# A change to a kernel

A Trainium2 kernel in Tile for eight cores. Each change is traced through the code before it is run; then its result is given, and at the end why.

## The inputs

From the reference program:

~~~python
kernel_name = 'mk_macaron_d1_jaxref_r2_a0cfcf'
_drawn_inputs = setup_float32
def setup_float32(seed: int=0):
    np.random.seed(seed)
    _w = jnp.asarray
    def _L0_attn_setup():
        import jax, jax.numpy as jnp
        import numpy as np
        import math
        B, T, E = (1, 1024, 512)
        H = 16
        D = E // H
        L = 64
        key = jax.random.key(0)
        ks = jax.random.split(key, 7)
        s = lambda fan: 1.0 / math.sqrt(fan)
        return {'hidden_states': jax.random.normal(ks[0], (B, T, E), dtype=jnp.float32), 'Wq': jax.random.normal(ks[1], (E, E), dtype=jnp.float32) * s(E), 'Wk_down': jax.random.normal(ks[2], (L, E), dtype=jnp.float32) * s(E), 'Wv_down': jax.random.normal(ks[3], (L, E), dtype=jnp.float32) * s(E), 'q_to_latent': jax.random.normal(ks[4], (H, D, L), dtype=jnp.float32) * s(D), 'v_up': jax.random.normal(ks[5], (H, L, D), dtype=jnp.float32) * s(L), 'Wout': jax.random.normal(ks[6], (E, E), dtype=jnp.float32) * s(E)}
    _L0_attn_in = _L0_attn_setup()
    def _L0_ffn_setup():
        import jax, jax.numpy as jnp
        import numpy as np
        CAPACITY_RATIO = 0.75
        key = jax.random.key(0)
        k1, k2, k3 = jax.random.split(key, 3)
        B, L, D = (4, 4096, 512)
        x = jax.random.normal(k1, (B, L, D), dtype=jnp.float32)
        w_router = jax.random.normal(k2, (D,), dtype=jnp.float32) * 0.02
        w_block = jax.random.normal(k3, (D, D), dtype=jnp.float32) * 0.02
        return {'x': x, 'w_router': w_router, 'w_block': w_block}
    _L0_ffn_in = _L0_ffn_setup()
    _d = {'L0_attn_hidden_states': _L0_attn_in['hidden_states'], 'L0_attn_Wq': _L0_attn_in['Wq'], 'L0_attn_Wk_down': _L0_attn_in['Wk_down'], 'L0_attn_Wv_down': _L0_attn_in['Wv_down'], 'L0_attn_q_to_latent': _L0_attn_in['q_to_latent'], 'L0_attn_v_up': _L0_attn_in['v_up'], 'L0_attn_Wout': _L0_attn_in['Wout'], 'L0_ffn_w_router': _L0_ffn_in['w_router'], 'L0_ffn_w_block': _L0_ffn_in['w_block']}
    _x0 = _d['L0_attn_hidden_states']
    _d['L0_attn_hidden_states'] = jax.random.normal(jax.random.fold_in(jax.random.key(0), 1), (8, 1024, 512), dtype=_x0.dtype)
    del _x0
    return _d
def setup_float32(seed=0):
    import zlib
    import numpy as np
    out = dict(_drawn_inputs(seed))
    spreads = {}
    factors = {}
    for name, (base, spread) in spreads.items():
        noise = np.random.default_rng([zlib.crc32(name.encode()), seed]).standard_normal(out[name].shape)
        drawn = base * np.exp(spread * noise) if base else spread * noise
        out[name] = jnp.asarray(drawn.astype(out[name].dtype))
    for name, factor in factors.items():
        out[name] = (out[name] * factor).astype(out[name].dtype)
    return out
def setup_inputs():
    return {k: jnp.asarray(v).astype(jnp.bfloat16) for k, v in setup_float32(0).items()}
~~~

## The kernel

This version passes the check below. Lines that stand in the diff are not repeated here, as marked.

~~~python
from concourse import bass, mybir
from concourse.libnrt import PhysicalAddress, get_dma_mask_from_physical, logical_to_physical_core_id
F = mybir.dt.float32
B = mybir.dt.bfloat16
AF = mybir.ActivationFunctionType
# ... lines 6 to 11 stand in the diff
EPS = 1e-5
def input_shard_spec():
    return {"L0_attn_hidden_states": (("core_a", "core_b", "hbm"), None, None)}
def kernel(tc, ins, outs):
    nc = tc.nc
    V, S, G, PE, SP = nc.vector, nc.scalar, nc.gpsimd, nc.tensor, nc.sync
    x_d = ins["L0_attn_hidden_states"]
    out = outs[0]
    pid = nc.partition_id()
    with tc.tile_pool(name="cst", bufs=1) as cst:
        wk_cm = tc.tile_pool(name="wk", bufs=2, reuse_waits="tile")
        wk = wk_cm.__enter__()
        psM_cm = tc.tile_pool(name="psM", bufs=1, space=PSUM, reuse_waits="tile")
        psM = psM_cm.__enter__()
        psS_cm = tc.tile_pool(name="psS", bufs=5, space=PSUM, reuse_waits="tile")
        ps = psS_cm.__enter__()
        su_cm = tc.tile_pool(name="su", bufs=1, reuse_waits="tile")
        su = su_cm.__enter__()
        x_sb = [su.tile([128, 2, E], B, name=f"x{i}") for i in range(4)]
        for i in range(4):
            SP.dma_start(out=x_sb[i][:], in_=x_d[0, i * 256:(i + 1) * 256, :].rearrange("(a p) d -> p a d", p=128))
        wb = su.tile([128, KT_, E], B, name="wb")
        SP.dma_start(out=wb[:], in_=ins["L0_ffn_w_block"][:, :].rearrange("(k p) e -> p k e", p=128))
        wq = su.tile([128, 4, E], B, name="wq")
        SP.dma_start(out=wq[:], in_=ins["L0_attn_Wq"][:, :].rearrange("(a p) e -> p a e", p=128))
        wo = su.tile([128, 4, E], B, name="wo")
        SP.dma_start(out=wo[:], in_=ins["L0_attn_Wout"][:, :].rearrange("(a p) e -> p a e", p=128))
        wcol = cst.tile([128, KT_, 2], B, name="wcol")
        S.dma_start(out=wcol[:, :, 0], in_=ins["L0_ffn_w_router"][:].rearrange("(k p) -> p k", p=128))
        G.memset(wcol[:, :, 1], 1.0)
        wl = su.tile([128, E], B, name="wl")
        S.dma_start(out=wl[0:64, :], in_=ins["L0_attn_Wk_down"][:, :])
        S.dma_start(out=wl[64:128, :], in_=ins["L0_attn_Wv_down"][:, :])
        q2l = su.tile([128, 4, L], B, name="q2l")
# ... lines 46 to 51 stand in the diff
        G.affine_select(out=ident[:], in_=ones[:], compare_op=ALU.is_equal, fill=0.0, base=0, pattern=[[-1, 128]], channel_multiplier=1)
        identf = cst.tile([128, 128], F, name="identf")
# ... lines 54 to 65 stand in the diff
        q2lT = cst.tile([64, 512], B, name="q2lT")
        woT = cst.tile([128, 4, E], B, name="woT")
        x1 = [cst.tile([128, E], F, name=f"x1_{i}") for i in range(NT)]
        s1 = cst.tile([128, NT], F, name="s1")
        s2 = cst.tile([128, NT], F, name="s2")
        Kc = [cst.tile([128, 4, CW], B, name=f"K{c}") for c in range(NCH)]
        Qc = [cst.tile([128, 4, CW], B, name=f"Q{c}") for c in range(NCH)]
        Vt = [cst.tile([128, H, 33], B, name=f"V{i}") for i in range(NT)]
        for i in range(NT):
            G.memset(Vt[i][:, :, 32:33], 1.0)
        yu = [cst.tile([128, 2, E], F, name=f"yu{c}") for c in range(NCH)]
        dl = [cst.tile([128, 2, E], B, name=f"dl{c}") for c in range(NCH)]
        recs = cst.tile([128, NCH, 4, 2, 4], F, name="recs")
        def broadcast_scores(pool, wkp, s_col, tag):
            srow = wkp.tile([128, T], F, name=f"srow{tag}", tag="srow", bufs=1)
            for h in range(2):
                rp = pool.tile([128, 512], F, name=f"rowp{tag}{h}", tag="s")
                for i in range(4):
                    ii = h * 4 + i
                    PE.matmul(rp[:, i * 128:(i + 1) * 128], lhsT=s_col[:, ii:ii + 1].to_broadcast([128, 128]), rhs=identf[:], start=True, stop=True)
                if h == 0:
# ... lines 87 to 174 stand in the diff
                for k in range(KT_):
                    PE.transpose(tp[:, a, k, :], x_sb[i2][:, a, k * 128:(k + 1) * 128], ident[:])
            t = su.tile([128, 2, KT_, 128], B, name=f"xT{i2}")
            S.copy(out=t[:], in_=tp[:])
# ... lines 179 to 219 stand in the diff
            for k in range(KT_):
                PE.matmul(hp[:], lhsT=xT[i // 2][:, i % 2, k, :], rhs=wc[:, k, :], start=(k == 0), stop=(k == KT_ - 1))
            g = su.tile([128, E], B, name=f"g1_{i}", tag="g1", bufs=8)
            S.activation(out=g[:], in_=hp[:], func=AF.Gelu_apprx_tanh, scale=rstd1[:, i:i + 1])
# ... lines 224 to 230 stand in the diff
            V.tensor_scalar(out=a1[:], in0=cnt[:], scalar1=KSEL - 0.5, scalar2=0.5, op0=ALU.is_lt, op1=ALU.mult)
# ... lines 232 to 268 stand in the diff
                diag = [(q, c, j) for j in range(4)]
# ... lines 270 to 387 stand in the diff
        tl_ = tl_cm.__enter__()
# ... lines 389 to 397 stand in the diff
                    V.scalar_tensor_tensor(out=mine[c][:, a, :], in0=dl[c][:, a, :], scalar=sel[:, a:a + 1], in1=yu[c][:, a, :], op0=ALU.mult, op1=ALU.add)
        with tc.collective(replica_groups=[list(range(8))], shared_outs=[e[:] for e in every], sems=NCH) as cc:
            for arm in tc.SwitchCoreId([mybir.EngineType.Pool, mybir.EngineType.SP], n=128):
                rank = arm.logical % 8
                root = arm.logical - rank
                dst = logical_to_physical_core_id(root, arm.node_id_4)
                pa = PhysicalAddress.from_phys(dst, node_id=arm.node_id_4)
                if rank != 0:
                    mask = get_dma_mask_from_physical(arm.pa.phys, dst)
                    for c in range(NCH):
                        cc.remote_dma(every[c][:, rank, :, :].rearrange("p a d -> p (a d)"), mine[c][:].rearrange("p a d -> p (a d)"),
                                      remote_sem=cc.sems[c], pid=pa.pnc, routing_id=pa.rid, dma_engine_mask=mask)
                else:
                    cc.wait_entry_barrier(synchronizes=[e[:] for e in every])
                    n = sum(bin(get_dma_mask_from_physical(logical_to_physical_core_id(root + r, arm.node_id_4), dst)).count("1") for r in range(1, 8))
                    for c in range(NCH):
                        SP.dma_start(out=out[0, c * 256:(c + 1) * 256, :].rearrange("(a p) d -> p a d", p=128), in_=mine[c][:])
                    for c in range(NCH):
                        cc.wait_inc(cc.sems[c], n, acquire=[every[c][:]])
                        for r in range(1, 8):
                            SP.dma_start(out=out[r, c * 256:(c + 1) * 256, :].rearrange("(a p) d -> p a d", p=128), in_=every[c][:, r, :, :])
        tl_cm.__exit__(None, None, None)
~~~

## The check

Each version is built for the chip and then run in the instruction-level simulator with its race detector on. The run must end, and the outputs must be finite and agree with the reference within bounds. A version can fail by a data race, a semaphore race, a deadlock, NaN or inf, wrong values, a read of memory that it has not written, or a refusal by the build. The simulator fills memory that was never written with NaN and refuses most reads of bytes that still belong to an earlier tile. Tile gives a tile its slot at its first write; tiles of one tag take their slots in the order in which the code first writes them, while other ready work may be reordered; a deadlock over slots is found when the kernel is built.

## Change 1, to the kernel above

~~~diff
--- before.py
+++ after.py
@@ -6,6 +6,7 @@
 ALU = mybir.AluOpType
 AX = mybir.AxisListType
 PSUM = bass.MemoryType.PSUM
+ET = mybir.EngineType
 T, E, H, D, L = 1024, 512, 16, 32, 64
 NT, KT_, NCH, CW = 8, 4, 4, 256
 KSEL = 768
@@ -46,6 +47,8 @@
         S.dma_start(out=q2l[:], in_=ins["L0_attn_q_to_latent"][:, :, :].rearrange("h d l -> (h d) l").rearrange("(a p) l -> p a l", p=128))
         vup = cst.tile([128, H, D], B, name="vup")
         S.dma_start(out=vup[64:128, :, :], in_=ins["L0_attn_v_up"][:, :, :].rearrange("h l d -> l h d"))
+        mhalf = cst.tile([128, 8], F, name="mhalf")
+        V.memset(mhalf[:], -0.5)
         ones = cst.tile([128, 128], B, name="ones")
         V.memset(ones[:], 1.0)
         ident = cst.tile([128, 128], B, name="ident")
@@ -54,12 +57,10 @@
         G.tensor_copy(out=identf[:], in_=ident[:])
         onem = cst.tile([128, 128], B, name="onem")
         V.memset(onem[:], 1.0 / E)
-        ut = cst.tile([128, 128], B, name="ut")
-        G.affine_select(out=ut[:], in_=ones[:], compare_op=ALU.is_gt, fill=0.0, base=0, pattern=[[1, 128]], channel_multiplier=-1)
-        mhalf = cst.tile([128, 8], F, name="mhalf")
-        V.memset(mhalf[:], -0.5)
         dum = cst.tile([128, 1], F, name="dum")
         S.activation(out=dum[:], in_=mhalf[:, 0:1], func=AF.Gelu_apprx_tanh)
+        ms_cm = tc.manual_schedule(engines={ET.PE, ET.Activation, ET.DVE, ET.Pool})
+        ms_cm.__enter__()
         wc = cst.tile([128, KT_, E], B, name="wc")
         wqT = cst.tile([128, KT_, E], B, name="wqT")
         wlT = cst.tile([128, KT_, 128], B, name="wlT")
@@ -87,88 +88,105 @@
                     V.tensor_copy(out=srow[:, :512], in_=rp[:])
                 else:
                     S.copy(out=srow[:, 512:], in_=rp[:])
-            eq = wkp.tile([128, NT, 128], B, name=f"eq{tag}", tag="eq", bufs=1)
-            for i in range(NT):
-                V.tensor_scalar(out=eq[:, i, :], in0=srow[:, i * 128:(i + 1) * 128], scalar1=s_col[:, i:i + 1], scalar2=None, op0=ALU.is_equal)
-            G.affine_select(out=eq[:], in_=eq[:], compare_op=ALU.is_gt, fill=0.0, base=0, pattern=[[0, NT], [1, 128]], channel_multiplier=-1)
-            return srow, eq
-        def rank_cols(pool, ptag, wkp, s_col, srow, eq, c, tag):
-            g = wkp.tile([128, NT, CW], B, name=f"G{tag}{c}", tag="G", bufs=4)
+            return srow
+        def rank_eq(wkp, s_col, srow, c, tag):
+            eq = wkp.tile([128, 2, 128], B, name=f"eq{tag}{c}", tag="eq", bufs=2)
+            for a in range(2):
+                i = 2 * c + a
+                V.tensor_scalar(out=eq[:, a, :], in0=srow[:, i * 128:(i + 1) * 128], scalar1=s_col[:, i:i + 1], scalar2=None, op0=ALU.is_equal)
+            G.affine_select(out=eq[:], in_=eq[:], compare_op=ALU.is_gt, fill=0.0, base=0, pattern=[[0, 2], [1, 128]], channel_multiplier=-1)
+            return eq
+        def rank_g(g, s_col, srow, c, Js):
             o = c * CW
-            for J in range(NT):
+            for J in Js:
                 w = min(max((J + 1) * 128 - o, 0), CW)
                 if w > 0:
                     V.tensor_scalar(out=g[:, J, :w], in0=srow[:, o:o + w], scalar1=s_col[:, J:J + 1], scalar2=None, op0=ALU.is_lt)
                 if w < CW:
                     V.tensor_scalar(out=g[:, J, w:], in0=srow[:, o + w:o + CW], scalar1=s_col[:, J:J + 1], scalar2=None, op0=ALU.is_le)
-            cnt = pool.tile([128, 2], F, name=f"cnt{tag}{c}", tag=ptag, **({"bufs": 2} if ptag == "ms" else {}))
+        def rank_cnt(cnt, g, eq):
             for a in range(2):
                 for J in range(NT):
                     PE.matmul(cnt[:, a:a + 1], lhsT=g[:, J, a * 128:(a + 1) * 128], rhs=ones[:, 0:1], start=(J == 0), stop=False)
-                PE.matmul(cnt[:, a:a + 1], lhsT=eq[:, 2 * c + a, :], rhs=ones[:, 0:1], start=False, stop=True)
-            return cnt
-        def stats(tiles, tag):
-            mvv = wk.tile([128, 2, 2], F, name=f"mv{tag}", tag="mv")
-            for j in range(2):
-                st = wk.tile([128, 6], F, name=f"st{tag}_{j}", tag="st", bufs=4)
-                V.bn_stats(out=st[:], in_=tiles[j])
-                V.bn_aggr(out=mvv[:, j, :], in_=st[:])
+                PE.matmul(cnt[:, a:a + 1], lhsT=eq[:, a, :], rhs=ones[:, 0:1], start=False, stop=True)
+        def evict(act, out, in_):
+            if act:
+                S.copy(out=out, in_=in_)
+            else:
+                V.tensor_copy(out=out, in_=in_)
+        def stats1(st2, tile_ap, j, tag):
+            st = wk.tile([128, 6], F, name=f"st{tag}_{j}", tag="st", bufs=4)
+            V.bn_stats(out=st[:], in_=tile_ap)
+            V.bn_aggr(out=st2[:, j, :], in_=st[:])
+        def rstd_of(mvv, tag):
             ve = wk.tile([128, 2], F, name=f"ve{tag}", tag="ve")
             V.tensor_scalar(out=ve[:], in0=mvv[:, :, 1], scalar1=EPS, scalar2=None, op0=ALU.add)
             rs = wk.tile([128, 2], F, name=f"rs{tag}", tag="rs")
             G.tensor_tensor(out=rs[:], in0=ve[:], in1=mhalf[:, 0:2], op=ALU.pow)
-            return mvv, rs
-        def transposed(src, tag):
+            return rs
+        def transposed(src, tag, act=False):
             tp = psM.tile([128, 2, KT_, 128], B, name=f"tp{tag}", tag="ms", bufs=2)
+            t = wk.tile([128, KT_, 2, 128], B, name=f"xt{tag}", tag="xt")
             for a in range(2):
                 for k in range(KT_):
                     PE.transpose(tp[:, a, k, :], src[:, a, k * 128:(k + 1) * 128], ident[:])
-            t = wk.tile([128, KT_, 2, 128], B, name=f"xt{tag}", tag="xt")
-            V.tensor_copy(out=t[:].rearrange("p k a c -> p a k c"), in_=tp[:])
+                evict(act, t[:, :, a, :], tp[:, a, :, :])
+                yield 512
             return t
-        def qkv(c):
-            mv_, rs = stats([x1[2 * c + j][:] for j in range(2)], f"l{c}")
+        def qkv(c, act=False):
+            mv_ = wk.tile([128, 2, 2], F, name=f"mvl{c}", tag="mv")
+            for j in range(2):
+                stats1(mv_, x1[2 * c + j][:], j, f"l{c}")
+            rs = rstd_of(mv_, f"l{c}")
+            yield 0
             xa = wk.tile([128, 2, E], B, name=f"xa{c}", tag="xa", bufs=2)
             for j in range(2):
                 V.tensor_scalar(out=xa[:, j, :], in0=x1[2 * c + j][:], scalar1=mv_[:, j, 0:1], scalar2=rs[:, j:j + 1], op0=ALU.subtract, op1=ALU.mult)
-            yield
-            xt = transposed(xa, f"a{c}")
-            yield
+            yield 0
+            xt = yield from transposed(xa, f"a{c}", act)
             lp = psM.tile([128, CW], F, name=f"lp{c}", tag="ms", bufs=2)
             for k in range(KT_):
                 PE.matmul(lp[:], lhsT=wlT[:, k, :], rhs=xt[:, k, :, :].rearrange("p a b -> p (a b)"), start=(k == 0), stop=(k == KT_ - 1))
             lat = wk.tile([128, CW], B, name=f"lat{c}", tag="lat")
             V.tensor_copy(out=lat[:], in_=lp[:])
-            yield
+            yield 1024
             for hq in range(2):
                 qp = psM.tile([128, 2, CW], F, name=f"qp{c}{hq}", tag="ms", bufs=2)
                 for a in range(2):
                     q = hq * 2 + a
                     for k in range(KT_):
                         PE.matmul(qp[:, a, :], lhsT=wqT[:, k, q * 128:(q + 1) * 128], rhs=xt[:, k, :, :].rearrange("p a b -> p (a b)"), start=(k == 0), stop=(k == KT_ - 1))
-                V.tensor_copy(out=Qc[c][:, 2 * hq:2 * hq + 2, :], in_=qp[:])
-                yield
+                    if a == 1:
+                        V.tensor_copy(out=Qc[c][:, 2 * hq:2 * hq + 2, :], in_=qp[:])
+                    yield 1024
                 kp = psM.tile([128, 2, CW], F, name=f"kp{c}{hq}", tag="ms", bufs=2)
                 for a in range(2):
                     q = hq * 2 + a
                     PE.matmul(kp[:, a, :], lhsT=q2lT[:, q * 128:(q + 1) * 128], rhs=lat[0:64, :], start=True, stop=True)
-                V.tensor_copy(out=Kc[c][:, 2 * hq:2 * hq + 2, :], in_=kp[:])
-                yield
+                evict(act, Kc[c][:, 2 * hq:2 * hq + 2, :], kp[:])
+                yield 256
             for j in range(2):
                 vp = psM.tile([128, E], F, name=f"vp{c}{j}", tag="ms", bufs=2)
                 PE.matmul(vp[:], lhsT=lat[64:128, j * 128:(j + 1) * 128], rhs=vup[64:128, :, :].rearrange("p h d -> p (h d)"), start=True, stop=True)
-                V.tensor_copy(out=Vt[2 * c + j][:, :, 0:32], in_=vp[:].rearrange("p (h d) -> p h d", d=32))
-                yield
+                evict(act, Vt[2 * c + j][:, :, 0:32], vp[:].rearrange("p (h d) -> p h d", d=32))
+                yield 256
         def run(gen):
             for _ in gen:
                 pass
+        NBN = 6
         wu = ps.tile([128, 512], F, name="wu", tag="s")
-        for r in range(24):
+        for r in range(30):
             PE.matmul(wu[:, 0:128], lhsT=ones[:], rhs=ones[:], start=True, stop=True)
         mv = cst.tile([128, NT, 2], F, name="mv1")
         ssq = cst.tile([128, NT], F, name="ssq")
+        ve1 = su.tile([128, NT], F, name="ve1")
+        rstd1 = cst.tile([128, NT], F, name="rstd1")
         scp = psM.tile([128, NT, 2], F, name="scp", tag="cx")
         xT = []
+        def score_mm(i2):
+            for a in range(2):
+                for k in range(KT_):
+                    PE.matmul(scp[:, i2 * 2 + a, :], lhsT=xT[i2][:, a, k, :], rhs=wcol[:, k, :], start=(k == 0), stop=(k == KT_ - 1))
         for i2 in range(4):
             tp = ps.tile([128, 2, KT_, 128], B, name=f"xtp{i2}", tag="s")
             for a in range(2):
@@ -179,41 +197,47 @@
             xT.append(t)
             for a in range(2):
                 i = i2 * 2 + a
-                if i2 < 2:
+                if i < NBN:
                     st = su.tile([128, 6], F, name=f"st1_{i}", tag="st", bufs=4)
                     V.bn_stats(out=st[:], in_=x_sb[i2][:, a, :])
                     V.bn_aggr(out=mv[:, i, :], in_=st[:])
-                else:
-                    jk = su.tile([128, E], B, name=f"jk{i}", tag="jk", bufs=2)
-                    S.activation(out=jk[:], in_=x_sb[i2][:, a, :], func=AF.Square, accum_out=ssq[:, i:i + 1])
-                for k in range(KT_):
-                    PE.matmul(scp[:, i, :], lhsT=t[:, a, k, :], rhs=wcol[:, k, :], start=(k == 0), stop=(k == KT_ - 1))
+            if i2 >= 1:
+                score_mm(i2 - 1)
+        for i in range(NBN, NT):
+            jk = su.tile([128, E], B, name=f"jk{i}", tag="jk", bufs=2)
+            S.activation(out=jk[:], in_=x_sb[i // 2][:, i % 2, :], func=AF.Square, accum_out=ssq[:, i:i + 1])
+        V.tensor_scalar(out=ve1[:, 0:NBN], in0=mv[:, 0:NBN, 1], scalar1=EPS, scalar2=None, op0=ALU.add)
+        G.tensor_tensor(out=rstd1[:, 0:NBN], in0=ve1[:, 0:NBN], in1=mhalf[:, 0:NBN], op=ALU.pow)
+        score_mm(3)
         swp = psM.tile([128, 1], F, name="swp", tag="ms", bufs=2)
         for k in range(KT_):
             PE.matmul(swp[:], lhsT=wcol[:, k, 0:1].to_broadcast([128, 128]), rhs=ones[:, 0:1], start=(k == 0), stop=(k == KT_ - 1))
         sumw = cst.tile([128, 1], F, name="sumw")
-        V.tensor_copy(out=sumw[:], in_=swp[:])
+        V.tensor_scalar(out=mv[:, NBN:, 0], in0=scp[:, NBN:, 1], scalar1=1.0 / E, scalar2=None, op0=ALU.mult)
+        V.tensor_tensor(out=mv[:, NBN:, 1], in0=mv[:, NBN:, 0], in1=mv[:, NBN:, 0], op=ALU.mult)
+        V.scalar_tensor_tensor(out=ve1[:, NBN:], in0=ssq[:, NBN:], scalar=1.0 / E, in1=mv[:, NBN:, 1], op0=ALU.mult, op1=ALU.subtract)
+        V.tensor_scalar(out=ve1[:, NBN:], in0=ve1[:, NBN:], scalar1=0.0, scalar2=EPS, op0=ALU.max, op1=ALU.add)
+        G.tensor_tensor(out=rstd1[:, NBN:], in0=ve1[:, NBN:], in1=mhalf[:, NBN:], op=ALU.pow)
         cm = ps.tile([128, E], F, name="cm", tag="s")
         for k in range(KT_):
             PE.matmul(cm[:], lhsT=onem[:], rhs=wb[:, k, :], start=(k == 0), stop=(k == KT_ - 1))
         cms = su.tile([128, E], B, name="cms")
         S.copy(out=cms[:], in_=cm[:])
-        for k in range(KT_):
-            (G if k < 2 else V).tensor_tensor(out=wc[:, k, :], in0=wb[:, k, :], in1=cms[:], op=ALU.subtract)
         tmp = su.tile([128, NT], F, name="tmp1", tag="tmp")
-        rstd1 = cst.tile([128, NT], F, name="rstd1")
-        ve1 = su.tile([128, NT], F, name="ve1")
-        V.tensor_scalar(out=ve1[:, 0:4], in0=mv[:, 0:4, 1], scalar1=EPS, scalar2=None, op0=ALU.add)
-        G.tensor_tensor(out=rstd1[:, 0:4], in0=ve1[:, 0:4], in1=mhalf[:, 0:4], op=ALU.pow)
-        V.tensor_scalar(out=mv[:, 4:8, 0], in0=scp[:, 4:8, 1], scalar1=1.0 / E, scalar2=None, op0=ALU.mult)
-        V.tensor_tensor(out=mv[:, 4:8, 1], in0=mv[:, 4:8, 0], in1=mv[:, 4:8, 0], op=ALU.mult)
-        V.scalar_tensor_tensor(out=ve1[:, 4:8], in0=ssq[:, 4:8], scalar=1.0 / E, in1=mv[:, 4:8, 1], op0=ALU.mult, op1=ALU.subtract)
-        V.tensor_scalar(out=ve1[:, 4:8], in0=ve1[:, 4:8], scalar1=0.0, scalar2=EPS, op0=ALU.max, op1=ALU.add)
-        G.tensor_tensor(out=rstd1[:, 4:8], in0=ve1[:, 4:8], in1=mhalf[:, 4:8], op=ALU.pow)
+        V.tensor_copy(out=sumw[:], in_=swp[:])
         V.tensor_scalar(out=tmp[:], in0=mv[:, :, 0], scalar1=sumw[:, 0:1], scalar2=None, op0=ALU.mult)
         V.tensor_tensor(out=tmp[:], in0=scp[:, :, 0], in1=tmp[:], op=ALU.subtract)
         V.tensor_tensor(out=s1[:], in0=tmp[:], in1=rstd1[:], op=ALU.mult)
-        srow, eq = broadcast_scores(ps, su, s1, "a")
+        for k in range(KT_):
+            (G if k < 2 else V).tensor_tensor(out=wc[:, k, :], in0=wb[:, k, :], in1=cms[:], op=ALU.subtract)
+        def wtrans(dst, srcs, parts=128):
+            tq = ps.tile([parts, E], B, name="tw", tag="s")
+            for a in range(4):
+                PE.transpose(tq[:, a * 128:(a + 1) * 128], srcs[a], ident[:])
+            S.copy(out=dst, in_=tq[:])
+        wtrans(wlT[:].rearrange("p a b -> p (a b)"), [wl[:, k * 128:(k + 1) * 128] for k in range(4)])
+        wtrans(q2lT[:], [q2l[:, a, :] for a in range(4)], 64)
+        srow = broadcast_scores(ps, su, s1, "a")
         gel = {}
         def ffn1_gelu(i):
             hp = ps.tile([128, E], F, name=f"h1_{i}", tag="s")
@@ -224,7 +248,14 @@
             gel[i] = g
         def ffn1_out(c):
             sl = slice(2 * c, 2 * c + 2)
-            cnt = rank_cols(ps, "s", su, s1, srow, eq, c, "a")
+            eq = rank_eq(su, s1, srow, c, "a")
+            g = su.tile([128, NT, CW], B, name=f"Ga{c}", tag="G", bufs=2)
+            rank_g(g, s1, srow, c, range(4))
+            yield 0
+            rank_g(g, s1, srow, c, range(4, 8))
+            yield 0
+            cnt = psM.tile([128, 2], F, name=f"cnta{c}", tag="ms", bufs=2)
+            rank_cnt(cnt, g, eq)
             a1 = su.tile([128, 2], F, name=f"a1{c}")
             c1 = su.tile([128, 2], F, name=f"c1{c}")
             c0 = su.tile([128, 2], F, name=f"c0{c}")
@@ -232,37 +263,145 @@
             V.scalar_tensor_tensor(out=c1[:], in0=a1[:], scalar=0.5, in1=rstd1[:, sl], op0=ALU.subtract, op1=ALU.mult)
             V.tensor_tensor(out=c0[:], in0=c1[:], in1=mv[:, sl, 0], op=ALU.mult)
             V.tensor_scalar(out=c1[:], in0=c1[:], scalar1=-1.0, scalar2=1.0, op0=ALU.mult, op1=ALU.add)
+            ys = []
             for a in range(2):
                 i = 2 * c + a
                 y = su.tile([128, E], F, name=f"y1_{i}", tag="y1", bufs=2)
-                G.tensor_scalar(out=y[:], in0=x_sb[c][:, a, :], scalar1=c1[:, a:a + 1], scalar2=c0[:, a:a + 1], op0=ALU.mult, op1=ALU.add)
-                V.scalar_tensor_tensor(out=x1[i][:], in0=gel[i][:], scalar=a1[:, a:a + 1], in1=y[:], op0=ALU.mult, op1=ALU.add)
+                (V if c == 0 else G).tensor_scalar(out=y[:], in0=x_sb[c][:, a, :], scalar1=c1[:, a:a + 1], scalar2=c0[:, a:a + 1], op0=ALU.mult, op1=ALU.add)
+                ys.append(y)
+            yield 36
+            for a in range(2):
+                i = 2 * c + a
+                V.scalar_tensor_tensor(out=x1[i][:], in0=gel[i][:], scalar=a1[:, a:a + 1], in1=ys[a][:], op0=ALU.mult, op1=ALU.add)
+            yield 0
         ffn1_gelu(0)
         ffn1_gelu(1)
-        def wtrans(dst, srcs, parts=128):
-            tq = ps.tile([parts, E], B, name="tw", tag="s")
-            for a in range(4):
-                PE.transpose(tq[:, a * 128:(a + 1) * 128], srcs[a], ident[:])
-            S.copy(out=dst, in_=tq[:])
-        wtrans(wlT[:].rearrange("p a b -> p (a b)"), [wl[:, k * 128:(k + 1) * 128] for k in range(4)])
-        wtrans(q2lT[:], [q2l[:, a, :] for a in range(4)], 64)
         for k in range(KT_):
             wtrans(wqT[:, k, :], [wq[:, a, k * 128:(k + 1) * 128] for a in range(4)])
-        ffn1_out(0)
-        run(qkv(0))
-        for i in range(2, NT):
-            ffn1_gelu(i)
-        for c in range(1, 4):
-            ffn1_out(c)
+        run(ffn1_out(0))
+        ffn1_gelu(2)
+        ffn1_gelu(3)
+        f1 = ffn1_out(1)
+        q0 = qkv(0, True)
+        next(q0)
+        next(q0)
+        next(f1)
+        next(f1)
+        ffn1_gelu(4)
+        ffn1_gelu(5)
+        next(q0)
+        next(q0)
+        next(f1)
+        ffn1_gelu(6)
+        next(q0)
+        ffn1_gelu(7)
         for q in range(4):
             wtrans(woT[:, q, :], [wo[:, a, q * 128:(q + 1) * 128] for a in range(4)])
-        su_cm.__exit__(None, None, None)
+        run(q0)
         psS_cm.__exit__(None, None, None)
         psL_cm = tc.tile_pool(name="psL", bufs=1, space=PSUM, reuse_waits="tile")
         psL = psL_cm.__enter__()
         ctxn = {}
-        slots = [0]
-        def attention(c):
+        cxt = {}
+        def post(c):
+            ct = yield from transposed(ctxn[c], f"c{c}")
+            x2 = wk.tile([128, 2, E], F, name=f"x2_{c}", tag="x2", bufs=2)
+            mv_ = wk.tile([128, 2, 2], F, name=f"mvf{c}", tag="mv")
+            for j in range(2):
+                op = psM.tile([128, E], F, name=f"op{c}{j}", tag="ms", bufs=2)
+                for q in range(4):
+                    PE.matmul(op[:], lhsT=ct[:, q, j, :], rhs=woT[:, q, :], start=(q == 0), stop=(q == 3))
+                V.tensor_tensor(out=x2[:, j, :], in0=op[:], in1=x1[2 * c + j][:], op=ALU.add)
+                yield 2048
+            for j in range(2):
+                stats1(mv_, x2[:, j, :], j, f"f{c}")
+            rs = rstd_of(mv_, f"f{c}")
+            yield 0
+            rh = wk.tile([128, 2], F, name=f"rh{c}", tag="rh")
+            V.tensor_scalar(out=rh[:], in0=rs[:], scalar1=0.5, scalar2=None, op0=ALU.mult)
+            xn = wk.tile([128, 2, E], B, name=f"xn{c}", tag="xn", bufs=2)
+            for j in range(2):
+                V.tensor_scalar(out=xn[:, j, :], in0=x2[:, j, :], scalar1=mv_[:, j, 0:1], scalar2=rh[:, j:j + 1], op0=ALU.subtract, op1=ALU.mult)
+            yield 0
+            xt = yield from transposed(xn, f"b{c}")
+            sp_ = psM.tile([128, 2, 2], F, name=f"sp{c}", tag="ms", bufs=2)
+            for j in range(2):
+                for k in range(KT_):
+                    PE.matmul(sp_[:, j, :], lhsT=xt[:, k, j, :], rhs=wcol[:, k, :], start=(k == 0), stop=(k == KT_ - 1))
+            V.tensor_copy(out=s2[:, 2 * c:2 * c + 2], in_=sp_[:, :, 0])
+            yield 16
+            hq = wk.tile([128, 2, E], B, name=f"hq{c}", tag="hq")
+            u = wk.tile([128, 2, E], B, name=f"u{c}", tag="u")
+            for j in range(2):
+                hp = psM.tile([128, E], F, name=f"h2_{c}{j}", tag="ms", bufs=2)
+                for k in range(KT_):
+                    PE.matmul(hp[:], lhsT=xt[:, k, j, :], rhs=wc[:, k, :], start=(k == 0), stop=(k == KT_ - 1))
+                V.tensor_scalar(out=hq[:, j, :], in0=hp[:], scalar1=0.5, scalar2=None, op0=ALU.mult)
+                G.tensor_tensor(out=u[:, j, :], in0=hq[:, j, :], in1=hq[:, j, :], op=ALU.mult)
+                yield 2048
+            yield 0
+            V.tensor_scalar(out=u[:], in0=u[:], scalar1=64 * 0.044715 * 0.7978845608, scalar2=4 * 0.7978845608, op0=ALU.mult, op1=ALU.add)
+            V.tensor_tensor(out=u[:], in0=u[:], in1=hq[:], op=ALU.mult)
+            G.tensor_tensor(out=yu[c][:, 0, :], in0=x2[:, 0, :], in1=xn[:, 0, :], op=ALU.add)
+            yield 0
+            S.activation(out=u[:], in_=u[:], func=AF.Tanh)
+            G.tensor_tensor(out=yu[c][:, 1, :], in0=x2[:, 1, :], in1=xn[:, 1, :], op=ALU.add)
+            yield 0
+            V.scalar_tensor_tensor(out=u[:], in0=u[:], scalar=1.0, in1=hq[:], op0=ALU.add, op1=ALU.mult)
+            yield 0
+            V.tensor_tensor(out=dl[c][:], in0=u[:], in1=xn[:], op=ALU.subtract)
+            yield 0
+        def logits(c, g, cap, dummy):
+            diag = g[0][1] == c
+            w = 384 if diag else 512
+            lg = psL.tile([128, cap, 512], F, name=f"lg{c}", tag=f"lg{cap}", bufs=1)
+            if dummy:
+                PE.matmul(lg[:, 0, :dummy], lhsT=ones[:], rhs=wc[:, 0, :dummy], start=True, stop=True)
+            for b in range(2):
+                for u, (q, sp, j) in enumerate(g):
+                    n = 128 if (diag and b) else CW
+                    PE.matmul(lg[:, u, b * CW:b * CW + n], lhsT=Kc[sp][32 * j:32 * j + 32, q, b * 128:(b + 1) * 128],
+                              rhs=Qc[c][32 * j:32 * j + 32, q, CW - n:CW], start=True, stop=True)
+            p = wk.tile([128, cap, 512], B, name=f"p{c}", tag=f"p{cap}", bufs=3)
+            n = len(g)
+            S.activation(out=p[:, :n, :w], in_=lg[:, :n, :w], func=AF.Exp, scale=0.125)
+            if diag:
+                v = p[:, :n, :].rearrange("p n (b w) -> p n b w", w=256)[:, :, :, 0:128]
+                G.affine_select(out=v, in_=v, pattern=[[0, n], [0, 2], [1, 128]], compare_op=ALU.is_ge, fill=0.0, base=0, channel_multiplier=-1)
+            return p
+        left = {}
+        def av(c, g, p):
+            diag = g[0][1] == c
+            if c not in ctxn:
+                ctxn[c] = wk.tile([128, 2, E], B, name=f"cn{c}", tag="cn", bufs=3)
+            for q in dict.fromkeys(un[0] for un in g):
+                us = [(u, sp, j) for u, (q_, sp, j) in enumerate(g) if q_ == q]
+                first = (c, q) not in cxt
+                if first:
+                    cxt[c, q] = psM.tile([128, 2, 4, 33], F, name=f"cx{c}_{q}", tag="cx", bufs=1)
+                    left[c, q] = 4 * (c + 1)
+                cx = cxt[c, q]
+                for b in range(2):
+                    for u, sp, j in us:
+                        for tt in range(2):
+                            if diag and b and not tt:
+                                continue
+                            o = b * CW + (0 if (diag and b) else tt * 128)
+                            PE.matmul(cx[:, tt, j, :], lhsT=p[:, u, o:o + 128], rhs=Vt[2 * sp + b][:, 4 * q + j, :],
+                                      start=first, stop=True, skip_group_check=True)
+                            first = False
+                left[c, q] -= len(us)
+                if left[c, q] == 0:
+                    V.reciprocal(out=recs[:, c, q, :, :], in_=cx[:, :, :, 32])
+                    V.tensor_tensor(out=ctxn[c][:, :, q * 128:(q + 1) * 128].rearrange("p a (j d) -> p a j d", d=32), in0=cx[:, :, :, 0:32],
+                                    in1=recs[:, c, q, :, :].unsqueeze(3).to_broadcast([128, 2, 4, 32]), op=ALU.mult)
+        import itertools
+        fills = [itertools.chain(f1, qkv(1, True)), itertools.chain(ffn1_out(2), qkv(2)), itertools.chain(ffn1_out(3), qkv(3), post(0)), itertools.chain(post(1), post(2))]
+        nfs = [1 + 14, 4 + 14, 4 + 14 + 15, 30]
+        slot = 0
+        pend = []
+        spent = 0
+        for c in range(NCH):
             units = []
             for q in range(4):
                 full = [(q, sp, j) for sp in range(c) for j in range(4)]
@@ -270,118 +409,31 @@
                 units += (full + diag) if q % 2 == 0 else (diag + full)
             groups, i = [], 0
             while i < len(units):
-                cap = 3 if slots[0] % 2 == 0 else 2
-                slots[0] += 1
+                cap = 3 if (slot + len(groups)) % 2 == 0 else 2
                 g = [units[i]]
                 i += 1
                 while i < len(units) and len(g) < cap and (units[i][1] == c) == (g[0][1] == c):
                     g.append(units[i])
                     i += 1
                 groups.append((g, cap))
-            left = {q: 4 * (c + 1) for q in range(4)}
-            cxt = {}
-            cn = wk.tile([128, 2, E], B, name=f"cn{c}", tag="cn", bufs=2)
-            ctxn[c] = cn
-            def logits(g, cap):
-                diag = g[0][1] == c
-                w = 384 if diag else 512
-                lg = psL.tile([128, cap, 512], F, name=f"lg{c}", tag=f"lg{cap}", bufs=1)
-                for b in range(2):
-                    for u, (q, sp, j) in enumerate(g):
-                        n = 128 if (diag and b) else CW
-                        PE.matmul(lg[:, u, b * CW:b * CW + n], lhsT=Kc[sp][32 * j:32 * j + 32, q, b * 128:(b + 1) * 128],
-                                  rhs=Qc[c][32 * j:32 * j + 32, q, CW - n:CW], start=True, stop=True)
-                p = wk.tile([128, cap, 512], B, name=f"p{c}", tag=f"p{cap}", bufs=3)
-                n = len(g)
-                S.activation(out=p[:, :n, :w], in_=lg[:, :n, :w], func=AF.Exp, scale=0.125)
-                if diag:
-                    v = p[:, :n, :].rearrange("p n (b w) -> p n b w", w=256)[:, :, :, 0:128]
-                    G.affine_select(out=v, in_=v, pattern=[[0, n], [0, 2], [1, 128]], compare_op=ALU.is_ge, fill=0.0, base=0, channel_multiplier=-1)
-                return p
-            def av(g, p):
-                diag = g[0][1] == c
-                for b in range(2):
-                    for u, (q, sp, j) in enumerate(g):
-                        for tt in range(2):
-                            if diag and b and not tt:
-                                continue
-                            first = q not in cxt
-                            if first:
-                                cxt[q] = psM.tile([128, 2, 4, 33], F, name=f"cx{c}_{q}", tag="cx", bufs=1)
-                            o = b * CW + (0 if (diag and b) else tt * 128)
-                            PE.matmul(cxt[q][:, tt, j, :], lhsT=p[:, u, o:o + 128], rhs=Vt[2 * sp + b][:, 4 * q + j, :],
-                                      start=first, stop=True, skip_group_check=True)
-                for (q, sp, j) in g:
-                    left[q] -= 1
-                    if left[q] == 0:
-                        V.reciprocal(out=recs[:, c, q, :, :], in_=cxt[q][:, :, :, 32])
-                        V.tensor_tensor(out=cn[:, :, q * 128:(q + 1) * 128].rearrange("p a (j d) -> p a j d", d=32), in0=cxt[q][:, :, :, 0:32],
-                                        in1=recs[:, c, q, :, :].unsqueeze(3).to_broadcast([128, 2, 4, 32]), op=ALU.mult)
-            pend = []
-            for g, cap in groups:
-                pend.append((g, logits(g, cap)))
-                yield len(groups)
+            done = 0
+            for k, (g, cap) in enumerate(groups):
+                p = logits(c, g, cap, 512 if spent < 700 else 0)
+                pend.append((c, g, p))
+                spent = 0
+                while done < nfs[c] and done < (k + 1) * nfs[c] / (0.92 * len(groups)):
+                    spent += next(fills[c], 0)
+                    done += 1
                 if len(pend) > 2:
                     av(*pend.pop(0))
-            for pp in pend:
-                av(*pp)
-        def post(c):
-            ct = transposed(ctxn[c], f"c{c}")
-            yield
-            x2 = wk.tile([128, 2, E], F, name=f"x2_{c}", tag="x2", bufs=2)
-            for j in range(2):
-                op = psM.tile([128, E], F, name=f"op{c}{j}", tag="ms", bufs=2)
-                for q in range(4):
-                    PE.matmul(op[:], lhsT=ct[:, q, j, :], rhs=woT[:, q, :], start=(q == 0), stop=(q == 3))
-                V.tensor_tensor(out=x2[:, j, :], in0=op[:], in1=x1[2 * c + j][:], op=ALU.add)
-                yield
-            mv_, rs = stats([x2[:, j, :] for j in range(2)], f"f{c}")
-            yield
-            rh = wk.tile([128, 2], F, name=f"rh{c}", tag="rh")
-            V.tensor_scalar(out=rh[:], in0=rs[:], scalar1=0.5, scalar2=None, op0=ALU.mult)
-            xn = wk.tile([128, 2, E], B, name=f"xn{c}", tag="xn", bufs=2)
-            for j in range(2):
-                V.tensor_scalar(out=xn[:, j, :], in0=x2[:, j, :], scalar1=mv_[:, j, 0:1], scalar2=rh[:, j:j + 1], op0=ALU.subtract, op1=ALU.mult)
-            yield
-            G.tensor_tensor(out=yu[c][:], in0=x2[:], in1=xn[:], op=ALU.add)
-            xt = transposed(xn, f"b{c}")
-            yield
-            sp_ = psM.tile([128, 2, 2], F, name=f"sp{c}", tag="ms", bufs=2)
-            for j in range(2):
-                for k in range(KT_):
-                    PE.matmul(sp_[:, j, :], lhsT=xt[:, k, j, :], rhs=wcol[:, k, :], start=(k == 0), stop=(k == KT_ - 1))
-            V.tensor_copy(out=s2[:, 2 * c:2 * c + 2], in_=sp_[:, :, 0])
-            yield
-            hq = wk.tile([128, 2, E], B, name=f"hq{c}", tag="hq")
-            for j in range(2):
-                hp = psM.tile([128, E], F, name=f"h2_{c}{j}", tag="ms", bufs=2)
-                for k in range(KT_):
-                    PE.matmul(hp[:], lhsT=xt[:, k, j, :], rhs=wc[:, k, :], start=(k == 0), stop=(k == KT_ - 1))
-                V.tensor_scalar(out=hq[:, j, :], in0=hp[:], scalar1=0.5, scalar2=None, op0=ALU.mult)
-                yield
-            u = wk.tile([128, 2, E], B, name=f"u{c}", tag="u")
-            G.tensor_tensor(out=u[:], in0=hq[:], in1=hq[:], op=ALU.mult)
-            yield
-            V.tensor_scalar(out=u[:], in0=u[:], scalar1=64 * 0.044715 * 0.7978845608, scalar2=4 * 0.7978845608, op0=ALU.mult, op1=ALU.add)
-            V.tensor_tensor(out=u[:], in0=u[:], in1=hq[:], op=ALU.mult)
-            yield
-            S.activation(out=u[:], in_=u[:], func=AF.Tanh)
-            yield
-            V.scalar_tensor_tensor(out=u[:], in0=u[:], scalar=1.0, in1=hq[:], op0=ALU.add, op1=ALU.mult)
-            V.tensor_tensor(out=dl[c][:], in0=u[:], in1=xn[:], op=ALU.subtract)
-            yield
-        import itertools
-        for c in range(NCH):
-            fill = itertools.chain(qkv(c + 1) if c < 3 else (), post(c - 1) if c else ())
-            nf = (9 if c < 3 else 0) + (13 if c else 0)
-            done = 0
-            for k, n in enumerate(attention(c)):
-                while done < nf and done < (k + 1) * nf / (0.85 * n):
-                    next(fill, None)
-                    done += 1
-            run(fill)
+            slot += len(groups)
+            run(fills[c])
+        for pp in pend:
+            av(*pp)
         run(post(NCH - 1))
+        ms_cm.__exit__(None, None, None)
         psL_cm.__exit__(None, None, None)
+        su_cm.__exit__(None, None, None)
         psM_cm.__exit__(None, None, None)
         wk_cm.__exit__(None, None, None)
         tl_cm = tc.tile_pool(name="tl", bufs=1, reuse_waits="tile")
@@ -389,9 +441,13 @@
         every = [tl_.tile([128, 8, 2, E], B, name=f"ev{c}") for c in range(NCH)]
         mine = [tl_.tile([128, 2, E], B, name=f"mine{c}") for c in range(NCH)]
         with tc.tile_pool(name="psT", bufs=8, space=PSUM, reuse_waits="tile") as ps:
-            srow, eq = broadcast_scores(ps, tl_, s2, "b")
+            srow2 = broadcast_scores(ps, tl_, s2, "b")
             for c in range(NCH):
-                cnt = rank_cols(ps, "s", tl_, s2, srow, eq, c, "b")
+                eq = rank_eq(tl_, s2, srow2, c, "b")
+                g = tl_.tile([128, NT, CW], B, name=f"Gb{c}", tag="G", bufs=2)
+                rank_g(g, s2, srow2, c, range(NT))
+                cnt = ps.tile([128, 2], F, name=f"cntb{c}", tag="s")
+                rank_cnt(cnt, g, eq)
                 sel = cst.tile([128, 2], F, name=f"sel{c}")
                 V.tensor_scalar(out=sel[:], in0=cnt[:], scalar1=KSEL - 0.5, scalar2=None, op0=ALU.is_lt)
                 for a in range(2):
~~~

### Trace

1. Hunks in order.
 - `ET` alias added.
 - `mhalf` memset moved up; `ut` dropped; `tc.manual_schedule` opened over PE, Activation, DVE and Pool.
 - Rank helpers: `eq` becomes [128,2,128] per chunk with bufs 2, tag `G` drops to 2 slots, and `cnt` is passed in.
 - `evict`, `stats1`, `rstd_of`; `transposed` and `qkv` become finer generators on tag `ms`.
 - Front end: `NBN = 6`, `score_mm` delayed one pair, `rstd1` in two slices, `wtrans` moved up.
 - `ffn1_out` becomes a generator; its `cnt` goes from tag `s` to `ms`. `f1` and `q0` are interleaved by hand.
 - `su` stays open to the end; `psS` closes first.
 - Attention: `cx` per (c, q), `pend` carried across chunks, `cn` bufs 3, dummy matmul into `lg`, `fills`.
 - Tail uses `srow2` and its own `G`, `eq` and `cnt`.

2. Names. `ut` appears in no remaining line. `mhalf` is memset before `dum` reads it and before every `pow`. `ffn1_out` uses the outer `srow`; the tail binds `srow2`, so the closure keeps the first. `ps` is rebound in the tail, after the last `ffn1_gelu` and `wtrans`. `ctxn[c]` in `post` is looked up only when the generator body starts.

3. Front-end statistics. Pairs i2 = 0, 1, 2 give `bn_aggr` for i = 0..5; `ssq[:, 6]` and `ssq[:, 7]` come from the Square pair. `score_mm` runs on 0, 1, 2 inside the loop and on 3 after it, so all eight `scp` columns exist before `scp[:, NBN:, 1]` is read. `ve1[:, 0:6]` and `ve1[:, 6:]` together cover eight columns, as do the two `rstd1` writes, and `s1` follows both. Every group in `scp` finishes before the next one starts, so a later `start=True` clears only bits, not finished sums. `wc` is written before `ffn1_gelu(0)`, and `wlT` and `q2lT` before `q0`.

4. Rank. `eq[:, a, :]` compares row block 2c+a against its own column, and pattern `[[0, 2], [1, 128]]` keeps the strict upper triangle as the eight-block form did. J in range(4) then range(4, 8) is the old loop cut in two, so all of `g` is written before `rank_cnt`.

5. Can the fixed order deadlock over slots? Four engines follow one trace, so a cycle needs a tile first written while the tile whose slot it takes still has later accesses. Tag `ms`, 2 slots, hand interleave: q0 twice (no PSUM), f1 twice (no PSUM), then q0 twice opens and fully evicts `tpa0`. The third f1 step opens `cnta1` and reads it in the same segment. Next q0 opens and reads `lp0`, and `run(q0)` goes on alone. Afterwards each chain runs one generator at a time, and `qp`, the longest-lived, ends at its `a == 1` copy. No two live tiles are overtaken.

6. Tags of `su`: `y1_2` and `y1_3` stay live from f1's third step until `fills[0]`; `y1_4` is first written in `fills[1]`, after `run(fills[0])`. `gel[2]` and `gel[3]` exist before f1 ends. `g1` has 8 slots for 8 tiles. Tag `s`: `wu` and four `xtp` tiles fill five slots, and every later user is read at once. All eight `ffn1_gelu` precede the exit of `psS`.

7. Tag `cx` has one slot, and a group may hold two heads blocks. For c = 0 the groups are 3 units of q0, then one q0 and one q1. `av` loops q outermost: q0's last unit runs both b, `left` goes 4, 1, 0, the reciprocal and multiply are traced, and only then is `cx0_1` created. For c = 3, q1's last full units share groups with q2's first, and the units of each q are contiguous, so the same order holds. `scp`, the first holder, is last read before `s1`.

8. Accumulation in `cx`: `first` is true once, on b = 0, tt = 0, which is never skipped. The bank's bits are then clear, and the other (tt, j) columns overwrite on first write and add after; this is the accumulate rule the Trainium skill gives for PSUM.

9. Is `post` traced ahead of the values it reads? At the end of chunk c two groups remain in `pend`; chunk c+1 pops them at k = 0 and k = 1. `post(2)` sits behind `post(1)`, whose yields are 2+2+1+1+2+1+2+1+4 = 16. With about 27 groups at c = 3, k = 0 and k = 1 take 2 and 3 steps in all, far short of 16. `post(0)` follows 4+13 = 17 steps in `fills[2]`, and `post(1)` runs a chunk later than its pops. `post(3)` follows the final flush.

10. Is K/Q/V ready? `run(fills[c])` completes `qkv(c+1)` before the next chunk's logits; f1's x1[2], x1[3] precede `qkv(1)` in the chain, and ffn1_out(2), (3) precede theirs. `cn3` needs `cn0` released, and `post(0)` ended in `run(fills[2])`. `p3` and `p2` alternate, so three pending groups hold at most two of either against 3 slots.

11. Split eviction: PE writes `tp[:, 1]` while `tp[:, 0]` of the same 2 KiB bank may be read by ACT or DVE. The Trainium skill makes simultaneous access an error, but the two accesses lie in one Tile tile, where any same-bank pair of engines is serialized. `t[:, :, a, :]` and `tp[:, a, :, :]` both have shape [128,4,128], with matching k and c.

12. Dummy matmul: `lg[:, 0, :512]` is one bank, with operands `ones` and `wc` long written. Real logits follow with K = 32 at row 32j in the same bank. Could these be two row tiles colliding? The dummy spans all 128 rows, so it includes row group j; the pair is not two disjoint row tiles, and the Trainium skill says MATMULs start and complete in program order. `start=True` then overwrites every column the Exp reads (384 or 512). Within a group each u has its own bank and a single j.

13. Space. PSUM: `ms` 2 + `cx` 1 + `psS` 5 = 8 banks, later `lg3` 3 + `lg2` 2 in place of the five. SBUF with `su` kept: `cst` about 83.5 KB, `wk` about 51 KB (p 15.4, x2 8.2, cn 6.1, five pairs of 4.1, lat 1), `su` about 59 KB; near 194,000 bytes against about 208 KiB, a margin of some 18 KB. Exits remain last-in first-out within SBUF (`su`, `wk`) and within PSUM (`psS`, then `psL`, `psM`).

14. Engines: the Pool operands `u`, `hq`, `x2`, `xn` and `yu` are all SBUF; the new `S.copy` evictions read PSUM, which ACT may do.

15. Weighing: no fault is met. The riskiest new access is the dummy write into a bank then used by a row tile, closed by its covering all rows and by PE order; next is the one-slot `cx`, closed by `for q in dict.fromkeys(...)`. What stays unseen is how the builder treats `manual_schedule`. The forecast is a pass.

Verdict before the run: it passes the check (chance of passing: 83 in 100).

### Result

The version passed the check.

## Why change 1 passed

A near version deadlocked:

~~~text
concourse.bass_interp.DeadlockException: Deadlock detected!
Tile cx0_1_760 (needed by I-761, InstMatmult from kernel.py::387) is waiting for a slot of tag 'cx' of pool 'psM' (bufs=1); all of that tag's slots are held by cx0_0_726.
If the tiles on a line above must be live at the same time, raise bufs= for their tag or give some of them another tag.
Core 0, ins I-762, InstMatmult from kernel.py::387 deadlocked waiting for instruction I-761, InstMatmult from kernel.py::387 to start in instruction I-762
Core 0, ins I-763, InstMatmult from kernel.py::387 deadlocked waiting for instruction I-762, InstMatmult from kernel.py::387 to start in instruction I-763
[cut]
~~~

From that version to this one:

~~~diff
--- before.py
+++ after.py
@@ -374,21 +374,23 @@
             diag = g[0][1] == c
             if c not in ctxn:
-                ctxn[c] = wk.tile([128, 2, E], B, name=f"cn{c}", tag="cn", bufs=2)
-            for b in range(2):
-                for u, (q, sp, j) in enumerate(g):
-                    for tt in range(2):
-                        if diag and b and not tt:
-                            continue
-                        first = (c, q) not in cxt
-                        if first:
-                            cxt[c, q] = psM.tile([128, 2, 4, 33], F, name=f"cx{c}_{q}", tag="cx", bufs=1)
-                            left[c, q] = 4 * (c + 1)
-                        o = b * CW + (0 if (diag and b) else tt * 128)
-                        PE.matmul(cxt[c, q][:, tt, j, :], lhsT=p[:, u, o:o + 128], rhs=Vt[2 * sp + b][:, 4 * q + j, :],
-                                  start=first, stop=True, skip_group_check=True)
-            for (q, sp, j) in g:
-                left[c, q] -= 1
+                ctxn[c] = wk.tile([128, 2, E], B, name=f"cn{c}", tag="cn", bufs=3)
+            for q in dict.fromkeys(un[0] for un in g):
+                us = [(u, sp, j) for u, (q_, sp, j) in enumerate(g) if q_ == q]
+                first = (c, q) not in cxt
+                if first:
+                    cxt[c, q] = psM.tile([128, 2, 4, 33], F, name=f"cx{c}_{q}", tag="cx", bufs=1)
+                    left[c, q] = 4 * (c + 1)
+                cx = cxt[c, q]
+                for b in range(2):
+                    for u, sp, j in us:
+                        for tt in range(2):
+                            if diag and b and not tt:
+                                continue
+                            o = b * CW + (0 if (diag and b) else tt * 128)
+                            PE.matmul(cx[:, tt, j, :], lhsT=p[:, u, o:o + 128], rhs=Vt[2 * sp + b][:, 4 * q + j, :],
+                                      start=first, stop=True, skip_group_check=True)
+                            first = False
+                left[c, q] -= len(us)
                 if left[c, q] == 0:
-                    cx = cxt[c, q]
                     V.reciprocal(out=recs[:, c, q, :, :], in_=cx[:, :, :, 32])
                     V.tensor_tensor(out=ctxn[c][:, :, q * 128:(q + 1) * 128].rearrange("p a (j d) -> p a j d", d=32), in0=cx[:, :, :, 0:32],
~~~

With one slot for tag `cx`, the easiest break is a group that spans two q blocks of heads. At c = 0 the caps run 3, 2, …, so the second group is the last q0 unit and the first q1 unit. PE follows its traced order under `tc.manual_schedule`, and Tile gives the slot at first write, so `cx0_1` may be first written only after every q0 matmul into `cx0_0` has been traced. `for q in dict.fromkeys(un[0] for un in g)` secures that: q0's matmuls for both b, the `left[c, q] -= len(us)` that reaches 0, `V.reciprocal` and the multiply all precede q1's first matmul.

The near version looped `for b in range(2)` outside the units. After q0's b = 0 matmuls it opened q1's tile, while q0's b = 1 matmul and the reciprocal were still to come. Its message names exactly this: `cx0_1_760`, needed by matmul I-761, waits for the slot held by `cx0_0_726`; I-762 waits behind I-761.

The kernel before change 1 had the same b-outer loop and one `cx` slot. It had no `manual_schedule`, so ready q0 work could likely go first.

The same diff raises `cn` from 2 to 3 slots. With 2, `cn2` would need `cn0` released before `post(0)`, traced after 17 fill steps, had read it: likely a second deadlock, not run.

The trace in hindsight. Step 7 decided it: it traced `left` as 4, 1, 0 and closed `cx0_0` before `cx0_1` was created. One sentence there is false: "For c = 3, q1's last full units share groups with q2's first". With 7, 16 and 22 groups in the earlier chunks and 8 groups of c = 3 before that run, it starts at cap 2, and 2+3+2+3+2 = 12 uses up q1's full units exactly, so q2 starts a new group. Such sharing occurs at c = 1, and the loop over q covers it. Step 9's 16 yields, 27 groups and 3 fill steps recount correctly. The pass settles step 15's doubt about how the builder treats `manual_schedule` for this trace; steps 11 and 12 about the chip remain as argued there.

To carry over. When a change fixes the issue order of engines around a one-slot tag, run the loop for a group that spans two owners of the slot. Check that the first owner's last read is traced before the second owner's first write.
